# A change to a kernel

A Trainium2 kernel in Tile for eight cores. Each change is traced through the code before it is run; then its result is given, and at the end why.

## The inputs

From the reference program:

~~~python
kernel_name = 'mk_xattn_ffn_d1_seqx_r8_882644'
~~~

The reference program's inputs, by name, type and shape, before any split over the cores:

~~~text
x: bfloat16 [1, 1024, 128]
ctx_768: bfloat16 [1, 6404, 96]
L0_xattn_q_w: bfloat16 [128, 128]
L0_xattn_q_b: bfloat16 [128]
L0_xattn_k_w: bfloat16 [96, 128]
L0_xattn_k_b: bfloat16 [128]
L0_xattn_v_w: bfloat16 [96, 128]
L0_xattn_v_b: bfloat16 [128]
L0_xattn_ln_g: bfloat16 [128]
L0_xattn_ln_b: bfloat16 [128]
L0_xattn_tln_g: bfloat16 [96]
L0_xattn_tln_b: bfloat16 [96]
L0_ffn_norm_w: bfloat16 [128]
L0_ffn_w1: bfloat16 [512, 128]
L0_ffn_w3: bfloat16 [512, 128]
L0_ffn_w2: bfloat16 [128, 512]
L0_ffn_gate_w: bfloat16 [8, 128]
L0_ffn_a1: bfloat16 [8, 16, 128]
L0_ffn_b1: bfloat16 [8, 512, 16]
L0_ffn_a3: bfloat16 [8, 16, 128]
L0_ffn_b3: bfloat16 [8, 512, 16]
L0_ffn_a2: bfloat16 [8, 16, 512]
L0_ffn_b2: bfloat16 [8, 128, 16]
~~~

## The kernel

This version passes the check below.

~~~python
import math
import contextlib
import struct
import concourse.bass as bass
import concourse.tile as tile
from concourse import mybir
F32 = mybir.dt.float32
BF16 = mybir.dt.bfloat16
F16 = mybir.dt.float16
I32 = mybir.dt.int32
ALU = mybir.AluOpType
ACTF = mybir.ActivationFunctionType
PSUM = bass.MemoryType.PSUM
H, DH, D, L, T, E = 16, 8, 128, 96, 128, 8
NT = 50
NL = 10
NO = 5
KW, VW = NO * 128, NO * 144
LOCAL = [(0, 2), (2, 4), (4, 6), (6, 10)]
SHIFT = -16.0
WARM0 = 6
WARM1 = 6
NLAST = 16
PJ, NPH = 7, 3
LO, HI = 1e-30, 1e25
SH2 = struct.unpack("<f", struct.pack("<I", 0xB800B800))[0]
ONE2 = struct.unpack("<f", struct.pack("<I", 0x3C003C00))[0]
def input_shard_spec():
    ranks = ("core_a", "core_b", "hbm")
    spec = {"x": (None, ranks, None)}
    for nm in ("a1", "b1", "a3", "b3", "a2", "b2"):
        spec["L0_ffn_" + nm] = (ranks, None, None)
    return spec
def kernel(tc, ins, outs):
    with contextlib.ExitStack() as st:
        _body(tc, ins, outs, st)
def _body(tc, ins, outs, st):
    nc = tc.nc
    x, ctx = ins["x"], ins["ctx_768"]
    out = outs[0]
    cpool = st.enter_context(tc.tile_pool(name="const", bufs=1))
    wpool = st.enter_context(tc.tile_pool(name="work", bufs=3))
    ppool = st.enter_context(tc.tile_pool(name="probs", bufs=4))
    def ct(shape, dt, name):
        return cpool.tile(shape, dt, name=name)
    def mm(o, lhsT, rhs, start=True, stop=True, **kw):
        return nc.tensor.matmul(o, lhsT, rhs, start=start, stop=stop, **kw)
    def ts(o, i, s1, s2, op0, op1=None):
        if op1 is None:
            return nc.vector.tensor_scalar(out=o, in0=i, scalar1=s1, scalar2=None, op0=op0)
        return nc.vector.tensor_scalar(out=o, in0=i, scalar1=s1, scalar2=s2, op0=op0, op1=op1)
    st.enter_context(tc.manual_schedule())
    x_sb = ct([T, D], BF16, "x_sb")
    ctx_sb = ct([128, NL, L], BF16, "ctx_sb")
    own_sb = ct([128, NO, L], BF16, "own_sb")
    ctx_v = ctx[0, 0:NL * 128].rearrange("(p j) l -> p j l", p=128)
    rows = ct([1, 6, 128], BF16, "rows")
    wq = ct([D, D], BF16, "wq")
    wk = ct([L, D], BF16, "wk")
    wv = ct([L, D], BF16, "wv")
    def row(eng, i, nm, n):
        eng.dma_start(out=rows[:, i, 0:n], in_=ins[nm][:].unsqueeze(0))
    nc.sync.dma_start(out=x_sb[:], in_=x[0])
    nc.scalar.dma_start(out=ctx_sb[:, 0:6], in_=ctx_v[:, 0:6])
    row(nc.sync, 0, "L0_xattn_ln_g", 128)
    row(nc.scalar, 1, "L0_xattn_ln_b", 128)
    nc.sync.dma_start(out=wk[:], in_=ins["L0_xattn_k_w"][:, :])
    nc.sync.dma_start(out=wq[:], in_=ins["L0_xattn_q_w"][:, :])
    nc.sync.dma_start(out=wv[:], in_=ins["L0_xattn_v_w"][:, :])
    pid = nc.sync.partition_id()
    nc.sync.dma_start(out=own_sb[:], in_=ctx[0, bass.ds(pid * (NO * 128) + NL * 128, NO * 128)].rearrange("(p j) l -> p j l", p=128))
    nc.sync.dma_start(out=ctx_sb[:, 6:10], in_=ctx_v[:, 6:10])
    row(nc.sync, 5, "L0_ffn_norm_w", 128)
    vb_row = ct([1, D], BF16, "vb_row")
    nc.sync.dma_start(out=vb_row[:], in_=ins["L0_xattn_v_b"][:].unsqueeze(0))
    c4 = ct([4, L], BF16, "c4")
    nc.sync.dma_start(out=c4[:], in_=ctx[0, 6400:6404])
    w1 = ct([128, 4, D], BF16, "w1")
    w3 = ct([128, 4, D], BF16, "w3")
    w2 = ct([D, 512], BF16, "w2")
    gw = ct([8, D], BF16, "gw")
    a1 = ct([16, D], BF16, "a1")
    a3 = ct([16, D], BF16, "a3")
    a2 = ct([16, 512], BF16, "a2")
    b1 = ct([128, 4, 16], BF16, "b1")
    b3 = ct([128, 4, 16], BF16, "b3")
    b2 = ct([128, 16], BF16, "b2")
    nc.sync.dma_start(out=w1[:], in_=ins["L0_ffn_w1"][:, :].rearrange("(a p) d -> p a d", p=128))
    nc.sync.dma_start(out=a1[:], in_=ins["L0_ffn_a1"][0])
    nc.sync.dma_start(out=b1[:], in_=ins["L0_ffn_b1"][0].rearrange("(a p) r -> p a r", p=128))
    nc.sync.dma_start(out=gw[:], in_=ins["L0_ffn_gate_w"][:, :])
    nc.sync.dma_start(out=w3[:], in_=ins["L0_ffn_w3"][:, :].rearrange("(a p) d -> p a d", p=128))
    nc.sync.dma_start(out=a3[:], in_=ins["L0_ffn_a3"][0])
    nc.sync.dma_start(out=b3[:], in_=ins["L0_ffn_b3"][0].rearrange("(a p) r -> p a r", p=128))
    nc.sync.dma_start(out=w2[:], in_=ins["L0_ffn_w2"][:, :])
    nc.sync.dma_start(out=a2[:], in_=ins["L0_ffn_a2"][0])
    nc.sync.dma_start(out=b2[:], in_=ins["L0_ffn_b2"][0])
    col = ct([128, 128], F32, "col")
    rowf = ct([128, 1], F32, "rowf")
    rowi = ct([128, 1], I32, "rowi")
    mhalf = ct([128, 8], F32, "mhalf")
    eps2 = ct([128, 1], F32, "eps2")
    ones = ct([128, 128], BF16, "ones")
    zer = ct([128, 512], BF16, "zer")
    warm = ct([128, 1], F32, "warm")
    cT = ct([128, NL, 128], F16, "cT")
    vA = ct([128, NL, H, DH + 1], F16, "vA")
    cTo = ct([128, NO, 128], F16, "cTo")
    vAo = ct([128, NO, H, DH + 1], F16, "vAo")
    cTa = ct([128, 8, KW], F16, "cTa")
    vAa = ct([128, 8, VW], F16, "vAa")
    U = [ct([128, 512], F16, "U%d" % i) for i in range(4)]
    nc.gpsimd.iota(rowf[:], pattern=[[0, 1]], base=0, channel_multiplier=1, allow_small_or_imprecise_dtypes=True)
    nc.gpsimd.iota(col[:], pattern=[[1, 128]], base=0, channel_multiplier=0, allow_small_or_imprecise_dtypes=True)
    nc.gpsimd.iota(rowi[:], pattern=[[0, 1]], base=0, channel_multiplier=1)
    nc.gpsimd.memset(ones[:], 1.0)
    row(nc.gpsimd, 2, "L0_xattn_q_b", 128)
    row(nc.gpsimd, 3, "L0_xattn_tln_g", 96)
    row(nc.gpsimd, 4, "L0_xattn_tln_b", 96)
    nc.gpsimd.memset(mhalf[:], -0.5)
    nc.gpsimd.memset(eps2[:], 1e-11)
    nc.vector.memset(zer[:].bitcast(F32), 0.0)
    nc.vector.memset(warm[:], 0.0)
    nc.scalar.activation(warm[:], warm[:], ACTF.Exp)
    def kT(j):
        if j < NL:
            return cT[:, j]
        r, k = divmod(j - NL, NO)
        return cTa[:, r, k * 128:(k + 1) * 128]
    def vE(j, h):
        if j < NL:
            return vA[:, j, h]
        r, k = divmod(j - NL, NO)
        o = k * 144 + h * 9
        return vAa[:, r, o:o + 9]
    ident = ct([128, 128], BF16, "ident")
    identh = ct([128, 128], F16, "identh")
    ts(identh[:], col[:], rowf[:], None, ALU.is_equal)
    ts(ident[:], col[:], rowf[:], None, ALU.is_equal)
    perm = ct([128, 128], BF16, "perm")
    permh = ct([128, 128], F16, "permh")
    ts(permh[:].rearrange("p (h q s) -> p h q s", h=2, s=4), col[:].rearrange("p (q h s) -> p h q s", h=2, s=4), rowf[:], None, ALU.is_equal)
    sh = ct([128, 3], I32, "sh")
    ts(sh[:, 0:1], rowi[:], 3, 3, ALU.logical_shift_right, ALU.bitwise_and)
    ts(sh[:, 1:2], rowi[:], 4, None, ALU.logical_shift_right)
    ts(sh[:, 2:3], rowi[:], 3, None, ALU.logical_shift_right)
    shf = ct([128, 3], F32, "shf")
    nc.vector.tensor_copy(out=shf[:], in_=sh[:])
    mask4 = ct([128, 4], F32, "mask4")
    ts(mask4[:], col[:, 0:4], shf[:, 0:1], None, ALU.is_equal)
    s_st = contextlib.ExitStack()
    psA = s_st.enter_context(tc.tile_pool(name="psA", bufs=1, space=PSUM))
    up = contextlib.ExitStack()
    ps0 = up.enter_context(tc.tile_pool(name="ps0", bufs=1, space=PSUM))
    pools = {}
    def newS():
        return pools["S"].tile([128, 1536], F32, name="S")
    def newM():
        return pools["M"].tile([128, 512], F32, name="m")
    ACC = {}
    def new_acc(pool):
        ACC[0] = pool.tile([128, 512], F32, name="acc")
        mm(ACC[0][:, 0:144], zer[:, 0:128], zer[:, 0:144], start=True, stop=False, skip_group_check=True)
    new_acc(psA)
    def stats_dve(src, n, eps_mul, eps_add, tag):
        s6 = wpool.tile([128, 6], F32, name="s6" + tag)
        mv = wpool.tile([128, 2], F32, name="mv" + tag)
        ve = wpool.tile([128, 1], F32, name="ve" + tag)
        r = wpool.tile([128, 1], F32, name="r" + tag)
        nc.vector.bn_stats(out=s6[0:n], in_=src)
        nc.vector.bn_aggr(out=mv[0:n], in_=s6[0:n])
        nc.gpsimd.tensor_scalar(out=ve[0:n], in0=mv[0:n, 1:2], scalar1=eps_mul, scalar2=eps_add, op0=ALU.mult, op1=ALU.add)
        nc.gpsimd.tensor_tensor(out=r[0:n], in0=ve[0:n], in1=mhalf[0:n, 0:1], op=ALU.pow)
        return mv, r
    GST = {}
    PREP = {g: (ctx_sb[:, a:b], cT[:, a:b], vA[:, a:b], b - a) for g, (a, b) in enumerate(LOCAL)}
    PREP["own"] = (own_sb[:], cTo[:], vAo[:], NO)
    def g_stats(g, part=None):
        src, _, _, n = PREP[g]
        if part in (None, 0):
            s6 = wpool.tile([128, NO, 6], F32, name="s6g")
            mv = wpool.tile([128, NO, 2], F32, name="mvg")
            r = wpool.tile([128, NO], F32, name="rg")
            GST[g] = (mv, r, s6)
        mv, r, s6 = GST[g]
        for k in range(n) if part is None else (range(0, n // 2), range(n // 2, n), ())[part]:
            nc.vector.bn_stats(out=s6[:, k], in_=src[:, k])
        if part in (None, 2):
            ve = wpool.tile([128, NO], F32, name="veg")
            for k in range(n):
                nc.vector.bn_aggr(out=mv[:, k], in_=s6[:, k])
            nc.gpsimd.tensor_scalar(out=ve[:, 0:n], in0=mv[:, 0:n, 1], scalar1=1e-5, scalar2=None, op0=ALU.add)
            nc.gpsimd.tensor_tensor(out=r[:, 0:n], in0=ve[:, 0:n], in1=mhalf[:, 0:n], op=ALU.pow)
    def g_norm(g):
        src, _, _, n = PREP[g]
        mv, r, _ = GST[g]
        cn = wpool.tile([128, NO, L], F16, name="cn")
        for k in range(n):
            ts(cn[:, k], src[:, k], mv[:, k, 0:1], r[:, k:k + 1], ALU.subtract, ALU.mult)
        GST[g] = cn
    def g_T(g, p1=None):
        _, dst, _, n = PREP[g]
        cn = GST[g]
        act = p1 is not None
        p1 = p1 or newM()
        p1b = p1[:].bitcast(F16)
        for k in range(n):
            nc.tensor.transpose(p1b[0:L, k * 128:(k + 1) * 128], cn[:, k], identh[:])
        o, i = dst[0:L].rearrange("p j n -> p (j n)"), p1b[0:L, 0:n * 128]
        if act:
            nc.scalar.activation(o, i, ACTF.Identity, bias=cols[0:L, 4:5], scale=cols[0:L, 3:4])
        else:
            ts(o, i, cols[0:L, 3:4], cols[0:L, 4:5], ALU.mult, ALU.add)
    def g_V(g, a=0, b=None):
        _, cTg, dst, n = PREP[g]
        b = n if b is None else b
        p3 = newM()
        for k in range(a, b):
            mm(p3[:, (k - a) * 128:(k - a + 1) * 128], cTg[0:L, k], wv[:])
        nc.vector.tensor_copy(out=dst[:, a:b, :, 0:DH], in_=p3[:, 0:(b - a) * 128].rearrange("p (j h d) -> p j h d", j=b - a, h=H))
    mvx, rx = stats_dve(x_sb[:], 128, 1.0 + 1e-5, 1e-10, "x")
    g_stats(0)
    p0 = [ps0.tile([128, 512], F32, name="p0_%d" % i) for i in range(7)]
    pT, pG, pTT, pus = p0[0], p0[1], p0[2], p0[3:7]
    pcol = pTT[:, 500:508]
    def fill(p, n, w=128):
        for k in range(n):
            mm(p[:, 0:w], zer[:, 0:128], zer[:, 0:w])
    fill(pus[0], WARM0, 512)
    fill(pus[0], 2)
    cols = ct([128, 6], F32, "cols")
    def pc(i, n):
        mm(pcol[0:n, i:i + 1], rows[:, i, 0:n], ones[0:1, 0:1])
    wkm = ct([128, 4, L], BF16, "wkm")
    xn = ct([T, D], F16, "xn")
    xnT = ct([D, T], F16, "xnT")
    qT = ct([128, 128], F16, "qT")
    isq = float(1.0 / (8.0 ** 0.5))
    wkp = pG[:].bitcast(BF16)[:, 512:512 + L]
    nc.tensor.transpose(wkp, wk[:], ident[0:L, 0:L])
    pc(0, 128)
    pc(1, 128)
    for j in range(4):
        nc.scalar.activation(wkm[:, j], wkp, ACTF.Copy, scale=mask4[:, j:j + 1])
    ts(xn[:], x_sb[:], mvx[:, 0:1], rx[:], ALU.subtract, ALU.mult)
    fill(pus[0], 1)
    mm(pT[:, 0:128], xn[:], permh[:])
    nc.vector.tensor_copy(out=cols[:, 0:2], in_=pcol[:, 0:2])
    g_stats(1, 0)
    pc(2, 128)
    nc.gpsimd.memset(U[0][96:128].bitcast(F32), SH2)
    nc.gpsimd.memset(cT[96:128, 0:2].bitcast(F32), ONE2)
    for i in range(1, 4):
        nc.gpsimd.memset(U[i][96:128].bitcast(F32), SH2)
    ts(xnT[:], pT[:, 0:128], cols[:, 0:1], cols[:, 1:2], ALU.mult, ALU.add)
    ts(cols[:, 2:3], pcol[:, 2:3], isq, None, ALU.mult)
    fill(pus[0], 4)
    mm(pT[:, 128:256], wq[:], xnT[:])
    nc.scalar.activation(qT[:], pT[:, 128:256], ACTF.Identity, bias=cols[:, 2:3], scale=isq)
    pc(3, 96)
    pc(4, 96)
    g_norm(0)
    g_stats(1, 1)
    nc.vector.tensor_copy(out=cols[0:L, 3:5], in_=pcol[0:L, 3:5])
    g_stats(1, 2)
    nc.gpsimd.memset(cT[96:128, 2:6].bitcast(F32), ONE2)
    g_stats(2, 0)
    g_stats(2, 1)
    fill(pus[0], 1)
    g_T(0, pG)
    for j in range(4):
        for i in range(4):
            pu = pT if i == 0 and j >= 2 else pus[i]
            mm(pu[0:L, j * 128:(j + 1) * 128], wkm[32 * i:32 * i + 32, j], qT[32 * i:32 * i + 32])
    for k in range(7):
        mm(ACC[0][:, 0:128], zer[:, 0:128], zer[:, 0:128], start=False, stop=False, skip_group_check=True)
    nc.vector.tensor_copy(out=U[0][0:L, 0:256], in_=pus[0][0:L, 0:256])
    nc.scalar.copy(out=U[0][0:L, 256:512], in_=pT[0:L, 256:512])
    nc.vector.tensor_copy(out=U[1][0:L], in_=pus[1][0:L])
    g_stats(2, 2)
    g_norm(1)
    nc.scalar.copy(out=U[2][0:L], in_=pus[2][0:L])
    nc.vector.tensor_copy(out=U[3][0:L], in_=pus[3][0:L])
    up.close()
    pools["S"] = s_st.enter_context(tc.tile_pool(name="psS", bufs=2, space=PSUM, reuse_waits="tile"))
    pools["M"] = s_st.enter_context(tc.tile_pool(name="psM", bufs=1, space=PSUM, reuse_waits="tile"))
    nc.gpsimd.memset(vA[:, :, :, DH:DH + 1], 1.0)
    nc.gpsimd.memset(cT[96:128, 6:NL].bitcast(F32), ONE2)
    nc.gpsimd.memset(cTo[96:128].bitcast(F32), ONE2)
    nc.gpsimd.memset(vAo[:, :, :, DH:DH + 1], 1.0)
    units = [(j, i) for i in range(4) for j in range(2)] + [(j, i) for j in range(2, NT - NLAST) for i in range(4)] + [(j, i) for i in range(4) for j in range(NT - NLAST, NT)]
    units.remove((PJ, 3))
    units = [(j, i, 0, 4) for j, i in units] + [(PJ, 3, NPH, 4)]
    blocks = [units[0:1], units[1:3]] + [units[k:k + 3] for k in range(3, 200, 3)]
    PS = {}
    PR = {}
    def parts(b):
        o = 0
        for j, i, h0, h1 in blocks[b]:
            yield o, j, i, h0, h1
            o += (h1 - h0) * 128
    def QK(b):
        ps = newS()
        for o, j, i, h0, h1 in parts(b):
            mm(ps[:, o:o + (h1 - h0) * 128], kT(j), U[i][:, h0 * 128:h1 * 128])
        PS[b] = ps
    def EXP(b):
        n = sum(u[3] - u[2] for u in blocks[b]) * 128
        pr = ppool.tile([128, 1536], BF16, name="pr")
        nc.scalar.activation(pr[:, 0:n], PS[b][:, 0:n], ACTF.Exp)
        PR[b] = pr
    def AVh(j, h, pr):
        mm(ACC[0][:, h * 9:h * 9 + 9], pr, vE(j, h), start=False, stop=False, skip_group_check=True)
    def AV(b):
        for o, j, i, h0, h1 in parts(b):
            for h in range(h0, h1):
                c = o + (h - h0) * 128
                AVh(j, i * 4 + h, PR[b][:, c:c + 128])
    PX = {}
    def px_qk(h):
        def f():
            p = newM()
            mm(p[:, 0:128], kT(PJ), U[3][:, h * 128:(h + 1) * 128])
            lx = wpool.tile([128, 128], F32, name="lx%d" % h)
            nc.vector.tensor_copy(out=lx[:], in_=p[:, 0:128])
            pr = wpool.tile([128, 128], BF16, name="px%d" % h)
            nc.gpsimd.tensor_tensor(out=pr[:], in0=euler[:], in1=lx[:], op=ALU.pow)
            PX[h] = pr
        return f
    def px_av(h):
        return lambda: AVh(PJ, 12 + h, PX[h][:])
    L4 = {}
    c4T = ct([128, 4], F16, "c4T")
    def l4a():
        L4["s"] = stats_dve(c4[:], 4, 1.0, 1e-5, "c4")
        m4s = wpool.tile([128, 1], I32, name="m4s")
        m4f = wpool.tile([128, 1], F32, name="m4f")
        m4 = wpool.tile([128, H], BF16, name="m4")
        maskh = wpool.tile([128, H], BF16, name="maskh")
        ts(m4s[:], rowi[:], 63, 2, ALU.bitwise_and, ALU.logical_shift_right)
        nc.vector.tensor_copy(out=m4f[:], in_=m4s[:])
        ts(m4[:], col[:, 0:16], m4f[:], None, ALU.is_equal)
        ts(maskh[:], col[:, 0:16], shf[:, 2:3], None, ALU.is_equal)
        L4["m4"], L4["maskh"] = m4, maskh
    def l4b():
        mv, r = L4["s"]
        cn = wpool.tile([4, L], F16, name="cn4")
        ts(cn[:], c4[:], mv[0:4, 0:1], r[0:4], ALU.subtract, ALU.mult)
        p1 = newM()
        p1b = p1[:].bitcast(F16)
        nc.tensor.transpose(p1b[0:L, 0:4], cn[:], identh[0:4, 0:4])
        nc.vector.memset(c4T[96:128], 1.0)
        ts(c4T[0:L], p1b[0:L, 0:4], cols[0:L, 3:4], cols[0:L, 4:5], ALU.mult, ALU.add)
        cr = wpool.tile([L, 2 * H, 4], F16, name="cr4")
        nc.vector.tensor_copy(out=cr[:], in_=c4T[0:L].unsqueeze(1).to_broadcast([L, 2 * H, 4]))
        L4["cr"] = cr
    def l4c():
        cr = L4["cr"][:].rearrange("p h n -> p (h n)")
        p = newM()
        mm(p[:, 0:64], wk[:], cr[:, 0:64])
        mm(p[:, 128:256], cr, wv[:])
        k4 = wpool.tile([D, 2, H, 4], F16, name="k4")
        for t in range(2):
            nc.vector.tensor_tensor(out=k4[:, t], in0=p[:, 0:64].rearrange("p (h n) -> p h n", h=H), in1=L4["maskh"][:].unsqueeze(2).to_broadcast([128, H, 4]), op=ALU.mult)
        v4 = wpool.tile([128, H, 9], F16, name="v4")
        m4 = L4["m4"]
        nc.vector.tensor_tensor(out=v4[:, :, 0:8], in0=p[:, 128:256].rearrange("p (h d) -> p h d", h=H), in1=m4[:].unsqueeze(2).to_broadcast([128, H, 8]), op=ALU.mult)
        nc.vector.tensor_copy(out=v4[:, :, 8], in_=m4[:])
        L4["k4"], L4["v4"] = k4, v4
    euler = ct([128, 128], F32, "euler")
    def l4d():
        p = newM()
        mm(p[:, 0:128], L4["k4"][:].rearrange("p t h n -> p (t h n)"), qT[:])
        lx = wpool.tile([128, 64], F32, name="lx4")
        pr = wpool.tile([128, 128], BF16, name="pr4")
        for t in range(2):
            r = slice(64 * t, 64 * t + 64)
            ts(lx[r], p[r, 64 * t:64 * t + 64], SHIFT, None, ALU.add)
        nc.vector.memset(pr[:], 0.0)
        L4["pr"], L4["lx"] = pr, lx
    def l4x():
        pr, lx = L4["pr"], L4["lx"]
        ex = wpool.tile([128, 64], BF16, name="ex4")
        nc.gpsimd.tensor_tensor(out=ex[:], in0=euler[:, 0:64], in1=lx[:], op=ALU.pow)
        for t in range(2):
            r = slice(64 * t, 64 * t + 64)
            nc.gpsimd.tensor_copy(out=pr[r, 64 * t:64 * t + 64], in_=ex[r])
    def l4e():
        pr = L4["pr"]
        mm(ACC[0][:, 0:144], pr[:], L4["v4"][:].rearrange("p h d -> p (h d)"), start=False, stop=False, skip_group_check=True)
    wo = ct([128, 3, 512], BF16, "wo")
    wa = ct([128, 8, 3, 512], BF16, "wa")
    gT = ct([D, 8], F32, "gT")
    xb = ct([T, D], F32, "xb")
    identf = ct([128, 128], F32, "identf")
    bT = ct([16, 3, 512], BF16, "bT")
    def f_xb():
        nc.vector.tensor_copy(out=identf[:], in_=ident[:])
        p = newM()
        nc.vector.tensor_copy(out=perm[:], in_=permh[:])
        mm(p[:, 0:128], ones[0:1, 0:128], vb_row[:], start=True, stop=False)
        mm(p[:, 0:128], perm[:], x_sb[:], start=False, stop=True)
        nc.vector.tensor_copy(out=xb[:], in_=p[:, 0:128])
    def f_gate():
        p = newM()
        pb = p[:].bitcast(BF16)
        mm(p[:, 256:257], rows[:, 5], ones[0:1, 0:1])
        nc.tensor.transpose(pb[:, 0:8], gw[:], ident[0:8, 0:8])
        nc.vector.tensor_copy(out=cols[:, 5:6], in_=p[:, 256:257])
        ts(gT[:], pb[:, 0:8], cols[:, 5:6], None, ALU.mult)
    def f_bT(i, b):
        def go():
            p = newM()
            pb = p[:].bitcast(BF16)
            for k in range(4):
                nc.tensor.transpose(pb[0:16, k * 128:(k + 1) * 128], b[:, k], ident[:])
            ts(bT[:, i], pb[0:16, 0:512], 2.0, None, ALU.mult)
        return go
    def f_b2T():
        p = newM()
        pb = p[:].bitcast(BF16)
        nc.tensor.transpose(pb[0:16, 0:128], b2[:], ident[:])
        ts(bT[:, 2, 0:128], pb[0:16, 0:128], 2.0, None, ALU.mult)
    def pieces(piece, evac):
        box = []
        def go(k):
            def run():
                if k == 0:
                    box.append(newM())
                piece(box[0], k)
                if k == 3:
                    evac(box[0])
            return run
        return [go(k) for k in range(4)]
    def f_W(i, w, a):
        def piece(p, k):
            o = p[:, k * 128:(k + 1) * 128]
            mm(o, a[:], bT[:, i, k * 128:(k + 1) * 128], start=True, stop=False)
            mm(o, w[:, k], ident[:], start=False, stop=True)
        return pieces(piece, lambda p: ts(wo[:, i], p[:], cols[:, 5:6], None, ALU.mult))
    def f_W2():
        def piece(p, k):
            o = p[:, k * 128:(k + 1) * 128]
            mm(o, a2[:, k * 128:(k + 1) * 128], bT[:, 2, 0:128], start=True, stop=False)
            mm(o, w2[:, k * 128:(k + 1) * 128], ident[:], start=False, stop=True)
        return pieces(piece, lambda p: nc.vector.tensor_copy(out=wo[:, 2], in_=p[:]))
    ranks = [list(range(8))]
    def share(dst, src):
        with tc.collective(replica_groups=ranks, shared_outs=[dst], sems=1) as cc:
            (recv,) = cc.sems
            inc = cc.remote_dma_broadcast_einops(dst, src, remote_sem=recv, repeat="R p f -> S p R f")
            cc.wait_inc(recv, inc, acquire=[dst])
    def f_share():
        share(wa[:].rearrange("p r i f -> p r (i f)"), wo[:].rearrange("p i f -> p (i f)"))
    rec = ct([128, H], F32, "rec")
    x2 = ct([T, D], F32, "x2")
    s6f = ct([T, 4, 6], F32, "s6f")
    xh = ct([T, D], F32, "xh")
    xhT = ct([D, T], BF16, "xhT")
    xhTf = ct([D, T], F32, "xhTf")
    mine = ct([T, D], BF16, "mine")
    flag = ct([1, 1], I32, "flag")
    every = ct([T, 8, D], BF16, "every")
    FLAG = {}
    f_st = contextlib.ExitStack()
    def normalise(g):
        a3 = ACC[0][:, 36 * g:36 * g + 36].rearrange("p (h d) -> p h d", h=4)
        rg = rec[:, 4 * g:4 * g + 4]
        xg = x2[:, 32 * g:32 * g + 32]
        nc.vector.reciprocal(out=rg, in_=a3[:, :, 8])
        nc.vector.tensor_tensor(out=xg.rearrange("p (h d) -> p h d", h=4), in0=a3[:, :, 0:8], in1=rg.unsqueeze(2).to_broadcast([128, 4, 8]), op=ALU.mult)
        nc.vector.tensor_add(out=xg, in0=xg, in1=xb[:, 32 * g:32 * g + 32])
        nc.vector.bn_stats(out=s6f[:, g], in_=xg)
    def finish(att, check=True):
        mv = wpool.tile([128, 2], F32, name="mvf")
        sd = wpool.tile([128, 1], F32, name="sdf")
        r2 = wpool.tile([128, 1], F32, name="rf")
        nc.vector.bn_aggr(out=mv[:], in_=s6f[:].rearrange("p g s -> p (g s)"))
        nc.scalar.activation(sd[:], mv[:, 1:2], ACTF.Sqrt, bias=eps2[:], scale=1.0 + 1e-6)
        nc.vector.reciprocal(out=r2[:], in_=sd[:])
        ts(xh[:], x2[:], mv[:, 0:1], r2[:], ALU.subtract, ALU.mult)
        nc.scalar.activation(warm[:], sd[:], ACTF.Silu)
        att.close()
        if check:
            FLAG["cc"] = f_st.enter_context(tc.collective(replica_groups=ranks, shared_outs=[every[:]], sems=2))
        ps = contextlib.ExitStack()
        psT = ps.enter_context(tc.tile_pool(name="psT", bufs=1, space=PSUM, reuse_waits="tile"))
        px = psT.tile([128, 512], F32, name="px")
        if check:
            for k in range(WARM1):
                mm(px[:], zer[:, 0:128], zer[:])
            g1 = wpool.tile([128, H], F32, name="g1")
            g2 = wpool.tile([128, H], F32, name="g2")
            good = wpool.tile([128, H], F32, name="good")
            nc.gpsimd.tensor_scalar(out=g1[:], in0=rec[:], scalar1=LO, scalar2=None, op0=ALU.is_ge)
            nc.gpsimd.tensor_scalar(out=g2[:], in0=rec[:], scalar1=HI, scalar2=None, op0=ALU.is_le)
            nc.gpsimd.tensor_tensor(out=good[:], in0=g1[:], in1=g2[:], op=ALU.mult)
            gs = wpool.tile([1, 1], F32, name="gs")
            nc.gpsimd.tensor_reduce(out=gs[:], in_=good[:], axis=mybir.AxisListType.XYZWC, op=ALU.add)
            nc.gpsimd.tensor_copy(out=flag[:], in_=gs[:])
        nc.tensor.transpose(px[:, 0:128], xh[:], identf[:])
        nc.vector.tensor_copy(out=xhT[:], in_=px[:, 0:128])
        nc.scalar.copy(out=xhTf[:], in_=px[:, 0:128])
        SG, P1, P3, AC, PO = {}, {}, {}, {}, {}
        def H1(e):
            ph = psT.tile([128, 512], F32, name="h1", bufs=2)
            for k in range(4):
                mm(ph[:, k * 128:(k + 1) * 128], wa[:, e, 0, k * 128:(k + 1) * 128], xhT[:])
            P1[e] = ph
            SG[e] = wpool.tile([128, 512], BF16, name="sg")
            AC[e] = wpool.tile([128, 512], BF16, name="ac")
        def H3(e):
            p3 = psT.tile([128, 512], F32, name="h3", bufs=3)
            for k in range(4):
                mm(p3[:, k * 128:(k + 1) * 128], wa[:, e, 1, k * 128:(k + 1) * 128], xhT[:])
            P3[e] = p3
        def SILU(e, a=0, b=512):
            nc.scalar.activation(SG[e][:, a:b], P1[e][:, a:b], ACTF.Silu)
        def MUL(e, a=0, b=512):
            nc.vector.tensor_tensor(out=AC[e][:, a:b], in0=SG[e][:, a:b], in1=P3[e][:, a:b], op=ALU.mult)
        def po(e):
            return PO[e][:, 0:128]
        def O(e, ks=range(4)):
            if ks[0] == 0:
                PO[e] = px if e % 3 == 2 else psT.tile([128, 512], F32, name="po", bufs=2)
            for k in ks:
                mm(po(e), AC[e][:, k * 128:(k + 1) * 128], wa[:, e, 2, k * 128:(k + 1) * 128], start=(k == 0), stop=(k == 3))
        def ADD(e):
            if 0 < e < 6:
                sc = wpool.tile([T, D], F32, name="sc")
                nc.scalar.activation(sc[:], po(e), ACTF.Copy, scale=wn[:, e:e + 1])
                nc.gpsimd.tensor_add(out=x2[:], in0=x2[:], in1=sc[:])
            else:
                o = mine if e == 7 and check else x2
                nc.vector.scalar_tensor_tensor(out=o[:], in0=po(e), scalar=wn[:, e:e + 1], in1=x2[:], op0=ALU.mult, op1=ALU.add)
                if o is x2 and e == 7:
                    nc.scalar.copy(out=mine[:], in_=x2[:])
        mx = wpool.tile([128, 8], F32, name="mx")
        nb = wpool.tile([128, 1], F32, name="nb")
        mk = wpool.tile([128, 8], F32, name="mk")
        th = wpool.tile([128, 8], F32, name="th")
        lg = wpool.tile([128, 8], F32, name="lg")
        wn = wpool.tile([128, 8], F32, name="wn")
        for e in range(8):
            H1(e)
            if e == 7:
                SILU(7, 0, 256)
                O(5)
                ADD(5)
                SILU(7, 256, 512)
            elif e == 0:
                SILU(0, 0, 256)
                SILU(0, 256, 512)
            else:
                SILU(e)
            if e == 2:
                nc.scalar.activation(th[:], lg[:], ACTF.Tanh, bias=nb[:])
                nc.gpsimd.tensor_tensor(out=wn[:], in0=th[:], in1=mk[:], op=ALU.mult)
                nc.gpsimd.tensor_tensor(out=wn[:], in0=wn[:], in1=mk[:], op=ALU.add)
            H3(e)
            if e == 0:
                mm(px[:, 128:136], xhTf[:], gT[:])
            if e == 0:
                MUL(0, 0, 256)
                MUL(0, 256, 512)
            elif e < 7:
                MUL(e)
            if e == 0:
                nc.vector.max(out=mx[:], in_=px[:, 128:136])
                nc.vector.tensor_copy(out=lg[:], in_=px[:, 128:136])
                ts(nb[:], mx[:, 0:1], mx[:, 1:2], -0.5, ALU.add, ALU.mult)
                nc.gpsimd.tensor_scalar(out=mk[:], in0=lg[:], scalar1=mx[:, 1:2], scalar2=0.5, op0=ALU.is_ge, op1=ALU.mult)
            if 2 <= e < 7:
                O(e - 2)
            if e == 3:
                ADD(0)
            if 3 <= e < 7:
                ADD(e - 2)
        MUL(7, 0, 256)
        O(6)
        MUL(7, 256, 512)
        O(7, (0, 1))
        O(7, (2, 3))
        if check:
            FLAG[0] = nc.values_load(flag[:], min_val=0, max_val=T * H)
        ADD(6)
        ADD(7)
        ps.close()
    def redo():
        r_st = contextlib.ExitStack()
        psA = r_st.enter_context(tc.tile_pool(name="rA", bufs=1, space=PSUM))
        pools["S"] = r_st.enter_context(tc.tile_pool(name="rS", bufs=2, space=PSUM))
        pools["M"] = r_st.enter_context(tc.tile_pool(name="rM", bufs=1, space=PSUM))
        new_acc(psA)
        for i in range(4):
            nc.vector.memset(U[i][96:128], 0.0)
        pm = ct([128, H, 5], F32, "pm")
        for h in range(H):
            for g in range(5):
                ps = newS()
                js = range(g * 12, min(g * 12 + 12, NT))
                u = U[h // 4][:, (h % 4) * 128:(h % 4 + 1) * 128]
                for k, j in enumerate(js):
                    mm(ps[:, k * 128:(k + 1) * 128], u, kT(j))
                n = len(js) * 128
                if g == 4:
                    mm(ps[:, n:n + 4], u, c4T[:])
                    n += 4
                nc.vector.reduce_max(out=pm[:, h, g:g + 1], in_=ps[:, 0:n], axis=mybir.AxisListType.X)
        s32 = ct([128, H], F32, "s32")
        nc.vector.reduce_max(out=s32[:], in_=pm[:], axis=mybir.AxisListType.X)
        ts(s32[:], s32[:], -1.0 / 32.0, None, ALU.mult)
        for h in range(H):
            sb = wpool.tile([128, 128], F32, name="sb")
            nc.vector.tensor_copy(out=sb[:], in_=s32[:, h:h + 1].to_broadcast([128, 128]))
            p = newM()
            mm(p[:, 0:128], sb[:], identf[:])
            nc.vector.tensor_copy(out=U[h // 4][96:128, (h % 4) * 128:(h % 4 + 1) * 128], in_=p[96:128, 0:128])
        blocks.append([(PJ, 3, 0, NPH)])
        for b in range(len(blocks)):
            QK(b)
            EXP(b)
            AV(b)
        v4 = ct([4, H, 9], F16, "v4x")
        p = newM()
        mm(p[0:4, 0:128], c4T[0:L], wv[:])
        nc.vector.memset(v4[:, :, 8:9], 1.0)
        nc.vector.tensor_copy(out=v4[:, :, 0:8], in_=p[0:4, 0:128].rearrange("p (h d) -> p h d", h=H))
        for i in range(4):
            p = newM()
            mm(p[0:4, :], c4T[:], U[i][:])
            pr = ppool.tile([128, 1536], BF16, name="pr")
            nc.scalar.activation(pr[0:4, 0:512], p[0:4, :], ACTF.Exp)
            for hh in range(4):
                h = i * 4 + hh
                mm(ACC[0][:, h * 9:h * 9 + 9], pr[0:4, hh * 128:(hh + 1) * 128], v4[:, h], start=False, stop=False, skip_group_check=True)
        for g in range(4):
            normalise(g)
        finish(r_st, check=False)
    QK(0)
    EXP(0)
    QK(1)
    EXP(1)
    nc.vector.memset(euler[:], math.e)
    kv = contextlib.ExitStack()
    kvc = kv.enter_context(tc.collective(replica_groups=ranks, shared_outs=[cTa[:], vAa[:]], sems=2))
    def sh_c():
        inc = kvc.remote_dma_broadcast_einops(cTa[:], cTo[:].rearrange("p j n -> p (j n)"), remote_sem=kvc.sems[0], repeat="R p f -> S p R f")
        kvc.wait_inc(kvc.sems[0], inc, acquire=[cTa[:]])
    def sh_v():
        inc = kvc.remote_dma_broadcast_einops(vAa[:], vAo[:].rearrange("p j h d -> p (j h d)"), remote_sem=kvc.sems[1], repeat="R p f -> S p R f")
        kvc.wait_inc(kvc.sems[1], inc, acquire=[vAa[:]])
        kv.close()
    NB = len(blocks)
    plan = [[] for _ in range(NB)]
    early = {
        0: [lambda: g_T(1), lambda: g_norm(2), lambda: g_stats(3, 0)],
        1: [lambda: g_V(0), lambda: g_stats(3, 1)],
        2: [lambda: g_T(2), lambda: g_stats(3, 2), lambda: g_stats("own", 0)],
        3: [lambda: g_V(1), lambda: g_stats("own", 1), lambda: g_stats("own", 2)],
        4: [lambda: g_V(2), lambda: g_norm(3)],
        5: [lambda: g_T(3), lambda: g_norm("own")],
        6: [lambda: g_V(3)],
        7: [lambda: g_T("own"), sh_c],
        8: [lambda: g_V("own", 0, 4)],
        9: [lambda: g_V("own", 4, 5), sh_v],
    }
    for k, fs in early.items():
        plan[k] += fs
    late = [f_xb, f_gate, f_bT(0, b1), f_bT(1, b3), f_b2T]
    for i, w, a in ((0, w1, a1), (1, w3, a3)):
        late += f_W(i, w, a)
    late += f_W2() + [f_share]
    plan[8].append(l4a)
    plan[9].append(px_qk(0))
    plan[11].append(l4b)
    plan[12].append(l4c)
    plan[13] += [l4d, l4x]
    plan[14].append(px_qk(1))
    for k, f in enumerate(late):
        plan[15 + 3 * k // 2].append(f)
    plan[36].append(l4e)
    plan[47].append(px_qk(2))
    plan[48].append(px_av(0))
    plan[54].append(px_av(1))
    plan[NB - 2].append(px_av(2))
    last = {}
    for g in range(4):
        blk = max(k for k, us in enumerate(blocks) for u in us if u[1] == g)
        last.setdefault(blk, []).append(g)
    for b in range(NB):
        if b + 2 < NB:
            QK(b + 2)
        for f in plan[b]:
            f()
        if b == 2:
            AV(0)
        if b > 1:
            AV(b - 1)
        if b + 2 == NB:
            pw = newM()
            for k in range(3):
                mm(pw[:], zer[:, 0:128], zer[:])
        if b + 2 < NB:
            EXP(b + 2)
        for g in last.get(b - 1, ()):
            normalise(g)
    AV(NB - 1)
    for k in range(2):
        mm(pw[:], zer[:, 0:128], zer[:])
    normalise(3)
    nc.scalar.activation(warm[:], warm[:], ACTF.Sqrt)
    finish(s_st)
    with tc.If(FLAG[0] != T * H):
        redo()
    cc = FLAG["cc"]
    incs = [cc.remote_dma_broadcast_einops(every[:, 4 * h:4 * h + 4], mine[64 * h:64 * h + 64], remote_sem=cc.sems[h], repeat="R (q s) f -> S (R q) s f", sizes={"s": 4}) for h in range(2)]
    for h in range(2):
        cc.wait_inc(cc.sems[h], incs[h], acquire=[every[:, 4 * h:4 * h + 4]])
    f_st.close()
    out_v = out[0].rearrange("(p s) d -> p s d", p=128)
    for h in range(2):
        nc.sync.dma_start(out=out_v[:, 4 * h:4 * h + 4], in_=every[:, 4 * h:4 * h + 4])
~~~

## The check

Each version is built for the chip and then run in the instruction-level simulator with its race detector on. The run must end, and the outputs must be finite and agree with the reference within bounds. A version can fail by a data race, a semaphore race, a deadlock, NaN or inf, wrong values, a read of memory that it has not written, or a refusal by the build. The simulator fills memory that was never written with NaN and refuses most reads of bytes that still belong to an earlier tile. Tile gives a tile its slot at its first write; tiles of one tag take their slots in the order in which the code first writes them, while other ready work may be reordered; a deadlock over slots is found when the kernel is built.

## Change 1, to the kernel above

~~~diff
--- before.py
+++ after.py
@@ -333,6 +333,7 @@
     c4T = ct([128, 4], F16, "c4T")
     def l4a():
         L4["s"] = stats_dve(c4[:], 4, 1.0, 1e-5, "c4")
+    def l4m():
         m4s = wpool.tile([128, 1], I32, name="m4s")
         m4f = wpool.tile([128, 1], F32, name="m4f")
         m4 = wpool.tile([128, H], BF16, name="m4")
@@ -671,17 +672,25 @@
     for i, w, a in ((0, w1, a1), (1, w3, a3)):
         late += f_W(i, w, a)
     late += f_W2() + [f_share]
-    plan[8].append(l4a)
-    plan[9].append(px_qk(0))
-    plan[11].append(l4b)
-    plan[12].append(l4c)
-    plan[13] += [l4d, l4x]
+    plan[6].append(l4a)
+    plan[10].append(px_qk(0))
+    for k, f in enumerate(late[:3]):
+        plan[11 + k].append(f)
     plan[14].append(px_qk(1))
-    for k, f in enumerate(late):
-        plan[15 + 3 * k // 2].append(f)
-    plan[36].append(l4e)
-    plan[47].append(px_qk(2))
-    plan[48].append(px_av(0))
+    plan[15].append(late[3])
+    plan[17].append(late[4])
+    plan[18].append(l4m)
+    late = late[5:]
+    for k in range(4):
+        plan[20 + 2 * k].append(late[k])
+        plan[30 + 2 * k].append(late[4 + k])
+        plan[39 + 2 * k].append(late[8 + k])
+    plan[27].append(l4b)
+    plan[29].append(l4c)
+    plan[37] += [l4d, l4x]
+    plan[47].append(late[12])
+    plan[49] += [px_qk(2), l4e]
+    plan[53].append(px_av(0))
     plan[54].append(px_av(1))
     plan[NB - 2].append(px_av(2))
     last = {}
~~~

### Trace

1. Hunks in order.
 - Hunk 1 splits `l4a`. The `stats_dve(c4...)` line stays in `l4a`; the `m4s`, `m4f`, `m4`, `maskh` lines and the two `L4[...]` stores become `l4m`. Work-pool tags only, no PSUM.
 - Hunk 2 rewrites the plan. `l4a` goes 8→6, `px_qk(0)` 9→10, `late[:3]` to 11, 12, 13, `px_qk(1)` stays at 14, `late[3]` to 15, `late[4]` to 17, `l4m` to 18.
 - The same hunk puts the remaining twelve weight pieces at 20..26, 30..36 and 39..45 by twos, `l4b` at 27, `l4c` at 29, `l4d, l4x` at 37, `f_share` at 47, `px_qk(2), l4e` at 49, and `px_av(0)` at 53. It touches tag "m" (one slot), `ACC[0]`, `wo`, `wa`, `cols`, `bT`, and the one semaphore inside `share`.

2. Length and contents of `late`. `[f_xb, f_gate, f_bT(0, b1), f_bT(1, b3), f_b2T]` is 5, two `f_W` lists add 8, `f_W2() + [f_share]` adds 5: total 18. After `late = late[5:]` there are 13: indices 0-3 are W1, 4-7 W3, 8-11 W2, 12 `f_share`. The loop appends `late[k]`, `late[4 + k]`, `late[8 + k]` for k = 0..3, then `late[12]`. Every entry is placed once, none is lost. The loops append the function objects themselves, so no late-bound loop variable is involved.

3. Is every plan index in range? There are 8 + 128 + 64 = 200 units; one is removed and one partial is appended, so 200. Blocks are 1 unit, then 2, then range(3, 200, 3) gives 66 more: NB = 68. The largest explicit index is 54 and `NB - 2` is 66. In range.

4. Names between the split halves. `l4b` reads `mv, r = L4["s"]`, written by `l4a` at 6, and runs at 27. `l4c` reads `L4["maskh"]` and `L4["m4"]`, written by `l4m` at 18, and runs at 29. `L4["cr"]` is written at 27 and read at 29; `L4["k4"]`, `L4["v4"]` are written at 29 and read at 37 and 49; `L4["pr"]`, `L4["lx"]` are written in `l4d` and read by `l4x` right after it. Each key exists before its read. `l4m` itself needs `rowi`, `col`, `shf`, all written before the loop.

5. Can a longer life of those work tiles collide with a slot? Tags "mvc4", "rc4", "m4", "maskh", "cr4", "k4", "v4", "pr4", "lx4" are each allocated once in a pool of three, so none is recycled. `px_qk` uses "lx%d" and "px%d" with h in the name, also one allocation each. No slot pressure arises from stretching them.

6. Deadlock question: `psM` has `bufs=1`, and `pieces` calls `newM()` at k == 0 and evacuates at k == 3. Does another `newM` fall inside an open group?
 - W1 is open from 20 to 26. Plans 21, 23, 25 are empty; the next `newM` user is `l4b` at 27, after `ts(wo[:, i], p[:], ...)` at 26.
 - W3 is open from 30 to 36. `l4c` at 29 allocates and reads before it; `l4d` at 37 comes after the evacuation at 36.
 - W2 is open from 39 to 45. Nothing else is at 39..45; `f_share` at 47 takes no "m" tile; `px_qk(2)` at 49 is the next.
 - The early part has `g_V("own", 4, 5)` at 9, `px_qk(0)` at 10, `f_xb` 11, `f_gate` 12, `f_bT` 13, `px_qk(1)` 14, `f_bT` 15, `f_b2T` 17. Each allocates and reads its own tile inside one function.
 - `pw = newM()` comes at b = 66, long after 49; `px_av(2)` there takes no "m" tile.
 No first write of an "m" tile must wait for a reader that the program issues later.

7. Within W pieces, `mm(o, a[:]..., start=True, stop=False)` and the closing matmul for the same 128 columns are consecutive. The Trainium skill's PSUM page says a start matmul clears the written bits over the whole bank, though not the data. Slice k's sum is complete before slice k + 1 starts, so clearing the bits does not harm it. The intervening QK and AV matmuls go to other banks.

8. Producers of weight inputs. `f_gate` at 12 writes `cols[:, 5:6]` and `gT`; W1's evacuation reads `cols[:, 5:6]` at 26, W3's at 36. `f_bT(0)` at 13 writes `bT[:, 0]`, read from 20; `f_bT(1)` at 15 writes `bT[:, 1]`, read from 30; `f_b2T` at 17 writes `bT[:, 2, 0:128]`, read from 39. `b1`, `b3`, `b2`, `gw`, `vb_row` are loaded by DMAs issued before the loop, so an earlier use can only wait. `wo` is filled at 26, 36, 45, then read by `f_share` at 47.

9. Does `px_qk(0)` at 10 find its operands? `kT(7)` is `cT[:, 7]`, written by `g_T(3)` at 5, its rows 96:128 by the memset before the loop. `U[3]` is ready. `euler` is memset before the loop. `PX[0]` is read at 53, `PX[1]` (14) at 54, `PX[2]` (49) at 66. `vE(7, h)` was filled by `g_V(3)` at 6.

10. The sharper question: `l4e` now adds into `ACC[0][:, 0:144]`, all four groups, at b = 49. Is that before the first `normalise`? The tail of 64 units starts at unit 135: group 0 has 135..150, group 1 151..166, group 2 167..182, group 3 183..199. Unit u lies in block 2 + (u - 3)//3, so unit 150 is in block 51. `for g in last.get(b - 1, ())` runs `normalise(0)` at b = 52. Group 1 ends in block 56 (b = 57), group 2 in 61 (b = 62), group 3 after the loop. At b = 49 the add precedes all of them by three trips. `px_av(0)` at 53 writes columns 108..116 only, which belong to group 3, normalised last. Its PE write shares the bank with the DVE read of `normalise(0)`, but Tile orders same-bank accesses of two engines. No contribution is missed.

11. `f_xb` at 11 writes `xb` and `identf`, first read at b = 52 and in `finish`. Early enough.

12. Collectives: `kv.close()` in `sh_v` at 9 precedes `share` at 47; the `every` collective is entered in `finish`, after 67. The three still open and close in the same order without nesting. `wa` is acquired at 47 and first read in `H1(0)`. Could the wait close a cycle, if it holds the Pool queue? Pool work behind it is the pow of `px_qk(2)` at 49, needed at 66; the send reads `wo`, whose evacuations are on DVE at or before 45. Every core sends before needing that work. No cycle.

13. Pool and DVE neighbours. At 6 `l4a` puts bn_stats and two Pool ops ahead of `sh_c` at 7; they need only `c4` and `mhalf`. `l4x` at 37 writes `pr` rows after the DVE memset in `l4d`, and Tile orders that pair; `l4e` reads `pr` twelve trips later. `c4T`, filled at 27, is otherwise read in `redo` alone.

14. Weighing: the change is a reordering with no new arithmetic, shape or tile. The riskiest access is `l4e` into `ACC[0]` at 49, closed by `last.get(b - 1, ())` first firing at b = 52. Next is the single "m" slot, closed by 27, 29, 37 and 49 falling outside 20..26, 30..36 and 39..45. No fault was found, so the forecast is a pass, with small remaining doubt about unseen collective timing.

Verdict before the run: it passes the check (chance of passing: 94 in 100).

### Result

The version passed the check.

## Why change 1 passed

A near version deadlocked:

~~~text
concourse.bass_interp.DeadlockException: Deadlock detected!
Tile m_1092 (needed by I-1093, InstMatmult from kernel.py::352) is waiting for a slot of tag 'm' (without tag= or offset=, a tile's tag is its name) of pool 'psM' (bufs=1); all of that tag's slots are held by m_993.
If the tiles on a line above must be live at the same time, raise bufs= for their tag or give some of them another tag.
Core 0, ins I-1095, InstTensorScalarPtr from kernel.py::51 deadlocked waiting for instruction I-1093, InstMatmult from kernel.py::352 to complete in instruction I-1095
[cut]
~~~

From that version to this one:

~~~diff
--- before.py
+++ after.py
@@ -681,11 +681,14 @@
     plan[17].append(late[4])
     plan[18].append(l4m)
-    for k, f in enumerate(late[5:]):
-        plan[19 + 2 * k].append(f)
-    plan[32].append(l4b)
-    plan[34].append(l4c)
-    plan[36] += [l4d, l4x]
-    plan[50].append(px_qk(2))
-    plan[51].append(l4e)
+    late = late[5:]
+    for k in range(4):
+        plan[20 + 2 * k].append(late[k])
+        plan[30 + 2 * k].append(late[4 + k])
+        plan[39 + 2 * k].append(late[8 + k])
+    plan[27].append(l4b)
+    plan[29].append(l4c)
+    plan[37] += [l4d, l4x]
+    plan[47].append(late[12])
+    plan[49] += [px_qk(2), l4e]
     plan[53].append(px_av(0))
     plan[54].append(px_av(1))
~~~

The place easiest to break is tag `m`: `psM` has `bufs=1`, and each `pieces` group takes its tile at `k == 0` and gives it up only after `evac(box[0])` at `k == 3`. Any `newM()` first written between those trips waits for a reader that the program issues later.

The near version placed `late[5:]` at `19 + 2 * k`: W1 at 19, 21, 23, 25; W3 at 27, 29, 31, 33; W2 at 35, 37, 39, 41. `plan[32].append(l4b)` falls inside W3. The message fits: I-1093 and I-1095 are two ids apart, as are the transpose and `ts(c4T[0:L], ...)` in `l4b` with its memset between. So m_1092 is `l4b`'s `p1`, and the holder m_993 is W3's box, the only `m` tile taken at 27 or later and still unread at 32. `l4d` at 36, inside W2, would have been a second cycle (not run).

This version puts W1 at 20 to 26, W3 at 30 to 36 and W2 at 39 to 45, with `l4b` at 27, `l4c` at 29 and `l4d` at 37, all in the gaps. `px_qk(2)` at 49 follows W2. The rule comes from the code and the message: one slot, first writes in program order, and `tc.manual_schedule()`, under which each engine issues its instructions in the order written.

On a chip. No chip run of this version is shown, and a pass in the simulator leaves that open.

The trace in hindsight. The forecast was right, and step 6 decided it by listing the `newM` users from trip 9 on against the three open groups; those at trips 0 to 8, which it does not name, come before the first group.

Step 13 is false: "is otherwise read in `redo` alone". `l4b` also reads `c4T`, in `nc.vector.tensor_copy(out=cr[:], in_=c4T[0:L]...)`; no harm follows, since that read comes after its writes.

Step 14 ranked `l4e` above the slot. The near version's `l4e` at 51 also came before `normalise(0)` at 52, and its message concerns the slot. Step 12 left open whether the wait holds Pool; by default `cc.wait_inc` executes nothing itself, and later accesses to `wa` wait. Its account of the Pool work behind the wait also leaves out the Pool instructions of `finish`, which does no harm, since every core sends at 47, before them. The pass settles both orderings in the checker only.

To carry over. When work is rescheduled around a one-slot PSUM tag, list the trips from each multi-trip tile's first write to its evacuation, and check that no other tile of that tag is first written inside that span.
